# A change to a kernel

A Trainium2 kernel in raw Bass. Each change is traced through the code before it is run; then its result is given, and at the end why.

## The inputs

From the reference program:

~~~python
kernel_name = 'mk_seq_postln_d1_jaxref_r4_5884d6'
~~~

The reference program's inputs, by name, type and shape:

~~~text
L0_attn_x: float32 [4, 2048, 256]
L0_attn_W_in: float32 [256, 1024]
L0_attn_conv_w: float32 [512, 4]
L0_attn_conv_b: float32 [512]
L0_attn_W_x: float32 [512, 48]
L0_attn_W_dt: float32 [16, 512]
L0_attn_b_dt: float32 [512]
L0_attn_A_log: float32 [512, 16]
L0_attn_D: float32 [512]
L0_attn_W_out: float32 [512, 256]
L0_ffn_w_gate: int32 [768, 256]
L0_ffn_w_up: int32 [768, 256]
L0_ffn_w_down: int32 [256, 768]
~~~

## The kernel

This version passes the check below. Parts that the changes do not touch are left out, as marked.

~~~python
from contextlib import ExitStack
import concourse.bass as bass
from concourse import mybir
F32 = mybir.dt.float32
I32 = mybir.dt.int32
ALU = mybir.AluOpType
ACT = mybir.ActivationFunctionType
P = 128
T = 512
TT = T // P
KCONV = 4
HALO = KCONV - 1
LN_EPS = 1e-5
W_SCALE = 1.0 / 127.0
EXP_SET = "natural_log_exp_and_others"
SILU_SET = "silu_and_others"
FILL_AT = {"xin0": (0, 0), "xin1": (1, 2), "yt0": (4,), "yt1": (5,), "yt2": (6,), "xin2": (6, 7), "yt3": (7,),
           "xin3": (8, 8), "conv0": (9, 10, 10, 11), "conv1": (12, 12, 13, 14), "o0": (14, 14, 15, 15),
           "o1": (15, 16, 16, 16), "o2": (16, 17, 17, 17), "o3": (18, 18, 18, 18), "conv2": (19, 19, 20, 21),
           "conv3": (21, 22, 23, 23), "x1t0": (24,), "x1t1": (24,), "res0": (24, 25), "gate0": (26, 26),
           "gate1": (27, 28), "gate2": (28, 29), "gate3": (30, 30), "gate4": (31, 32), "gate5": (32, 33),
           "res1": (34, 34), "res2": (35, 36), "dtb": (36, 37, 38, 38), "res3": (39, 40), "ct": (40, 40, 40, 41),
           "dt0": (41,), "up0": (42, 42), "up1": (43, 44), "up2": (44, 45), "dt1": (46,), "up3": (46, 47),
           "up4": (48, 48), "up5": (49, 50), "dt2": (50,), "down0": (51, 51, 51, 52, 52, 52), "dt3": (53,),
           "down1": (53, 53, 54, 54, 54, 55), "down2": (55, 55, 55, 56, 56, 56), "down3": (57, 57, 57, 57, 58, 58)}
FILLS = list(FILL_AT)
FRONT = ("xin", "conv", "res", "dtb", "ct", "dt")
F_FILLS = [name for name in FILLS if name.rstrip("0123456789") in FRONT]
K_FILLS = [name for name in FILLS if name not in F_FILLS]
NF, NK = len(F_FILLS), len(K_FILLS)
F_AT = {name: n for n, name in enumerate(F_FILLS)}
K_AT = {name: n for n, name in enumerate(K_FILLS)}
FILL_BANKS, HT_BANKS = 3, 3
TURN_AT = (0, 0, 1, 2)
ACT_LAG, DVE_LAG, POOL_LAG = 3, 1, 5
def filled(names, beat, lag):
    return [name for name in names if FILL_AT[name][-1] == beat - lag]
STATS1 = FILL_AT["o3"][-1] + DVE_LAG
RSTD1, SHIFT1, NORM1 = STATS1 + ACT_LAG, STATS1 + 2, STATS1 + 2 + ACT_LAG
STATS2 = FILL_AT["down3"][-1] + DVE_LAG
RSTD2, SHIFT2, NORM2 = STATS2 + 1, STATS2 + 2, STATS2 + 3
SILU_U = FILL_AT["conv3"][-1] + ACT_LAG
SILU_G = FILL_AT["gate5"][-1] + ACT_LAG
SILU_Z = FILL_AT["res3"][-1] + ACT_LAG
AHEAD = 4
SILUS = sorted((SILU_U, SILU_Z, SILU_G))
DT_LAG = 3
GATE_Y = [FILL_AT[f"yt{m}"][-1] + DVE_LAG + POOL_LAG for m in range(4)]
TIMES_U = [min(60 + m, FILL_AT[f"dt{m}"][-1] + DT_LAG + POOL_LAG) for m in range(4)]
assert NORM2 < 64 and all(b - a > AHEAD + 1 for a, b in zip(SILUS, SILUS[1:]))
assert max(FILL_AT[f"dt{m}"][-1] for m in range(4)) + DT_LAG < 64
def mamba_swiglu(nc, x, x_t, w_in, conv_w, conv_b, w_x, w_dt, b_dt, a_log, d_skip, w_out, w_gate_t, w_up_t,
                 w_down_t, out):
    rows, DM = x.shape
    DI = w_out.shape[0]
    NS = a_log.shape[1]
    R = w_dt.shape[0]
    HID = w_down_t.shape[0]
    SEQ = 2048
    NCH = rows // T
    PER_SEQ = SEQ // T
    KK, DB, HB = DM // P, DI // P, HID // P
    NH = NS * DB
    NHT = NS * TT
    PIECE = 2
    NB = NS // PIECE
    assert NH == NHT and DB == TT == 4 and KK == 2 and HB == 6 and NS == 16 and R == 16
    DBU = 4
# ... lines 69 to 71 left out
    b_rows = nc.dram_tensor("b_rows", [NS, T], F32, kind="Internal").ap()
    with ExitStack() as ctx:
        def sb(name, shape, dt=F32):
            return ctx.enter_context(nc.sbuf_tensor(name, shape, dt))
        def bank(name):
            return ctx.enter_context(nc.psum_tensor(name, [P, T], F32))
        def sem(name):
            return ctx.enter_context(nc.semaphore(name))
        win_s = sb("win_s", [P, KK, 2 * DI])
        wx_s = sb("wx_s", [P, DB, 48])
        wc_s = sb("wc_s", [P, DB, NS])
        wdt_s = sb("wdt_s", [R + 1, DI])
        wout_s = sb("wout_s", [P, DB, DM])
        wg_s = sb("wg_s", [P, KK, HID])
        wu_s = sb("wu_s", [P, KK, HID])
        wd_s = sb("wd_s", [P, HB, DM])
        convw_s = sb("convw_s", [P, DB, KCONV])
        convb_s = sb("convb_s", [P, DB])
        a_s = sb("a_s", [P, DB, NS])
        d_s = sb("d_s", [P, DB])
        diag = sb("diag", [P, DB, KCONV, P])
# ... lines 93 to 98 left out
        delta = sb("delta", [P, 2, DB, T])
        du = sb("du", [P, 2, DB, T])
        xd = sb("xd", [48, T])
        ct = sb("ct", [P, 2, TT, NS])
        brep = sb("brep", [P, 2, PIECE, T])
        dbu = sb("dbu", [P, DBU, T])
        da_ahead = sb("da_ahead", [P, AHEAD, T])
        h = sb("h", [P, 2, DB, T])
        carry = sb("carry", [P, 2, NS, DB])
        acc = sb("acc", [P, 2, TT, DI])
        kb = sb("kb", [P, HB, T])
        xr = sb("xr", [P, 2, TT, DM])
        x1t = sb("x1t", [P, KK, T])
        bn = sb("bn", [P, TT, 6])
        mean_gap, mean2, sq = sb("mean_gap", [P, TT]), sb("mean2", [P, TT]), sb("sq", [P, TT])
        rstd = sb("rstd", [P, TT])
        nmr = sb("nmr", [P, TT])
        da = [bank(f"da{n}") for n in range(2)]
        ht = [bank(f"ht{n}") for n in range(HT_BANKS)]
        fill_banks = [bank(f"fill{n}") for n in range(FILL_BANKS)]
        win_loaded, conv_loaded, w_loaded = sem("win_loaded"), sem("conv_loaded"), sem("w_loaded")
        ident_zero, ident_ready, tiles_set = sem("ident_zero"), sem("ident_ready"), sem("tiles_set")
        diag_ready, a_exp, a_ready, w_ready = sem("diag_ready"), sem("a_exp"), sem("a_ready"), sem("w_ready")
        da_ready, dbu_ready, h_ready = sem("da_ready"), sem("dbu_ready"), sem("h_ready")
        ht_ready, acc_done = sem("ht_ready"), sem("acc_done")
        carry_saved, carry_reset = sem("carry_saved"), sem("carry_reset")
        xt_loaded, fp_ready, xin_ready = sem("xt_loaded"), sem("fp_ready"), sem("xin_ready")
        res_raw, conv_raw, u_ready, z_ready = sem("res_raw"), sem("conv_raw"), sem("u_ready"), sem("z_ready")
        xd_ready, ct_ready, softplus_step = sem("xd_ready"), sem("ct_ready"), sem("softplus_step")
        delta_ready, du_ready, b_written = sem("delta_ready"), sem("du_ready"), sem("b_written")
        b_loaded = [sem(f"b_loaded{n}") for n in range(2)]
        xr_loaded = [sem(f"xr_loaded{n}") for n in range(2)]
        kp_ready, skip_done = sem("kp_ready"), sem("skip_done")
        y_ready, res1_done, x1t_ready = sem("y_ready"), sem("res1_done"), sem("x1t_ready")
        gate_raw, gate_ready, hid_ready = sem("gate_raw"), sem("gate_ready"), sem("hid_ready")
        res2_done, bn_done, stats_ready = sem("res2_done"), sem("bn_done"), sem("stats_ready")
        stats_step = sem("stats_step")
        rstd_step, nmr_ready, x1_ready = sem("rstd_step"), sem("nmr_ready"), sem("x1_ready")
        o_ready, out_stored = sem("o_ready"), sem("out_stored")
        block = ctx.enter_context(nc.Block())
        def after(eng, semaphore, value):
            if not isinstance(value, int) or value > 0:
                eng.wait_ge(semaphore, value)
        def fill_bank(name):
            return fill_banks[FILLS.index(name) % FILL_BANKS]
        def ahead(beat):
            for start in SILUS:
                if start < beat <= start + AHEAD:
                    return beat - start - 1
            return None
        def steps(eng, step):
            step(0, 0, None)
            with eng.Fori(0, (NCH - 2) // 2) as j:
                step(2 * j + 1, 1, j)
                step(2 * j + 2, 0, j)
            step(NCH - 1, 1, None)
        @block.sync
        def _(sp):
            def load_xt(token):
                sp.dma_start(xt_s[:, :, :], xt_v[:, :, bass.ds(token, T)]).then_inc(xt_loaded, 16)
            def tokens(flat, start):
                return flat[bass.ds(start, T * DM)].rearrange("(t p d) -> p t d", p=P, t=TT)
            def load_x(c, par):
                sp.dma_start(xr[:, par, :, :], tokens(x_flat, c * (T * DM))).then_inc(xr_loaded[par], 16)
            def write_b(c):
                for half in range(2):
                    after(sp, b_loaded[half], 8 * NB * c)
                after(sp, xd_ready, 2 * c + 2)
                sp.dma_start(b_rows, xd[32:32 + NS, :]).then_inc(b_written, 16)
            def spread_b(c, p, later=0):
                if p == 0:
                    after(sp, b_written, c * 16 + 16 * (later + 1))
                else:
                    after(sp, dbu_ready, c * NH + (later * NH + (p - 1) * PIECE * DB))
                sp.dma_start(brep[:, p % 2, :, :],
                             b_rows[p * PIECE:(p + 1) * PIECE, :].partition_broadcast(P)).then_inc(b_loaded[p % 2], 16)
# ... lines 175 to 178 left out
            w_x_v = w_x.rearrange("(m p) n -> p m n", p=P)
            sp.dma_start(wx_s[:, :, 0:R], w_x_v[:, :, 0:R]).then_inc(w_loaded, 16)
            sp.dma_start(wx_s[:, :, 32:32 + NS], w_x_v[:, :, R:R + NS]).then_inc(w_loaded, 16)
            sp.dma_start(wc_s[:, :, :], w_x_v[:, :, R + NS:R + 2 * NS]).then_inc(w_loaded, 16)
            sp.dma_start(wdt_s[0:R, :], w_dt).then_inc(w_loaded, 16)
            sp.dma_start(wdt_s[R:R + 1, :], b_dt.rearrange("(a n) -> a n", a=1)).then_inc(w_loaded, 16)
            sp.dma_start(a_s[:, :, :], a_log.rearrange("(m p) n -> p m n", p=P)).then_inc(w_loaded, 16)
            sp.dma_start(d_s[:, :], d_skip).then_inc(w_loaded, 16)
            sp.dma_start(wout_s[:, :, :], w_out.rearrange("(m p) n -> p m n", p=P)).then_inc(w_loaded, 16)
            for tile, w in ((wg_s, w_gate_t), (wu_s, w_up_t), (wd_s, w_down_t)):
                sp.dma_start(tile[:, :, :].bitcast(I32), w.rearrange("(k p) n -> p k n", p=P)).then_inc(w_loaded, 16)
            load_x(0, 0)
            load_x(1, 1)
            after(sp, fp_ready, F_AT["res3"] + 1)
            load_xt(T)
            write_b(0)
            spread_b(0, 0)
            spread_b(0, 1)
            def step(i, par, j):
                first, last = [isinstance(i, int) and i == c for c in (0, NCH - 1)]
                for p in range(2, NB):
                    spread_b(i, p)
                if not last:
                    write_b(i + 1)
                    after(sp, dbu_ready, i * NH + (NB - 1) * PIECE * DB)
                    load_xt((i + 2) % NCH * T)
                    spread_b(i, 0, 1)
                    spread_b(i, 1, 1)
                if not first:
                    sp.wait_ge(o_ready, TT * i)
                    sp.dma_start(tokens(out_flat, (i - 1) * (T * DM)), xr[:, 1 - par, :, :]).then_inc(out_stored, 16)
                if not first and not last:
                    sp.wait_ge(out_stored, 16 * i)
                    load_x(i + 1, 1 - par)
            steps(sp, step)
            after(sp, o_ready, TT * NCH)
            sp.dma_start(tokens(out_flat, (NCH - 1) * T * DM), xr[:, (NCH - 1) % 2, :, :]).then_inc(out_stored, 16)
            sp.wait_ge(xt_loaded, 16 * (NCH + 1))
            sp.wait_ge(out_stored, 16 * NCH)
            sp.wait_ge(b_written, 16 * NCH)
        @block.tensor
        def _(pe):
            taken = {}
            for m in range(4):
                taken[f"xin{m}"] = (xin_ready, DB + 1, m + 2)
                taken[f"conv{m}"] = (conv_raw, DB, m + 1)
                taken[f"res{m}"] = (res_raw, DB, m + 1)
                taken[f"dt{m}"] = (delta_ready, DB, m + 1)
                taken[f"yt{m}"] = (skip_done, DB, m + 1)
                taken[f"o{m}"] = (res1_done, TT, m + 1)
                taken[f"down{m}"] = (res2_done, TT, TT + m + 1)
            taken["dtb"] = (xd_ready, 2, 2)
            taken["ct"] = (ct_ready, 1, 1)
            for k in range(KK):
                taken[f"x1t{k}"] = (x1t_ready, KK, k + 1)
            for m in range(HB):
                taken[f"gate{m}"] = (gate_raw, HB, m + 1)
                taken[f"up{m}"] = (hid_ready, HB, m + 1)
            def wait_bank(i, name):
                n, back_by, seen = FILLS.index(name), 0, False
                while True:
                    n -= FILL_BANKS
                    if n < 0:
                        n = max(k for k in range(len(FILLS)) if (k - n) % FILL_BANKS == 0)
                        back_by += 1
                        if isinstance(i, int) and i - back_by < -1:
                            return
                    front = FILLS[n] in F_FILLS
                    later = (1 if front else -1) - back_by
                    if isinstance(i, int) and not 0 <= i + later < NCH or not front and seen:
                        continue
                    s, per, count = taken[FILLS[n]]
                    pe.wait_ge(s, i * per + (later * per + count))
                    if front or not back_by:
                        return
                    seen = True
            def in_proj(c, name, m, k):
                if k == 0:
                    pe.wait_ge(xt_loaded, 16 * (c + 1))
                    wait_bank(c - 1, name)
                mm = nc.tensor.matmul(fill_bank(name)[:, :], win_s[:, k, m * P:(m + 1) * P], xt_s[:, k, :],
                                      start=(k == 0), stop=(k == KK - 1))
                if k == KK - 1:
                    mm.then_inc(fp_ready, 1)
            def conv(c, name, m, k):
                if k == 0:
                    pe.wait_ge(xin_ready, c * (DB + 1) + m + 2)
                    wait_bank(c - 1, name)
                mm = nc.tensor.matmul(fill_bank(name)[:, :], diag[:, m, k, :], xin[:, m, k:k + T],
                                      start=(k == 0), stop=(k == KCONV - 1))
                if k == KCONV - 1:
                    mm.then_inc(fp_ready, 1)
            def dt_b(c, par, m):
                if m == 0:
                    pe.wait_ge(u_ready, c + 1)
                    wait_bank(c - 1, "dtb")
                mm = nc.tensor.matmul(fill_bank("dtb")[0:48, :], wx_s[:, m, :], u[:, par, m, :],
                                      start=(m == 0), stop=(m == DB - 1))
                if m == DB - 1:
                    mm.then_inc(fp_ready, 1)
            def c_rows(c, par, t):
                if t == 0:
                    wait_bank(c - 1, "ct")
                for m in range(DB):
                    mm = nc.tensor.matmul(fill_bank("ct")[:, t * NS:(t + 1) * NS], u[:, par, m, t * P:(t + 1) * P],
                                          wc_s[:, m, :], start=(m == 0), stop=(m == DB - 1))
                if t == TT - 1:
                    mm.then_inc(fp_ready, 1)
            def dt_proj(c, name, m):
                pe.wait_ge(xd_ready, 2 * c + 1)
                wait_bank(c - 1, name)
                nc.tensor.matmul(fill_bank(name)[:, :], wdt_s[:, m * P:(m + 1) * P], xd[0:R + 1, :],
                                 start=True, stop=True).then_inc(fp_ready, 1)
            def turn_sum(c, name, par, m):
                pe.wait_ge(acc_done, (c + 1) * NHT)
                wait_bank(c + 1, name)
                for t in range(TT):
                    mm = nc.tensor.transpose(fill_bank(name)[:, t * P:(t + 1) * P],
                                             acc[:, par, t, m * P:(m + 1) * P], ident[:, :])
                mm.then_inc(kp_ready, 1)
            def out_proj(c, name, t, m):
                if m == 0:
                    pe.wait_ge(y_ready, (c + 1) * DB)
                    wait_bank(c + 1, name)
                mm = nc.tensor.matmul(fill_bank(name)[:, 0:DM], kb[:, m, t * P:(t + 1) * P], wout_s[:, m, :],
                                      start=(m == 0), stop=(m == DB - 1))
                if m == DB - 1:
                    mm.then_inc(kp_ready, 1)
            def turn_x1(c, name, par, k):
                pe.wait_ge(x1_ready, (c + 1) * TT)
                wait_bank(c + 1, name)
                for t in range(TT):
                    mm = nc.tensor.transpose(fill_bank(name)[:, t * P:(t + 1) * P],
                                             xr[:, par, t, k * P:(k + 1) * P], ident[:, :])
                mm.then_inc(kp_ready, 1)
            def hidden(c, name, w, n, k):
                if k == 0:
                    pe.wait_ge(x1t_ready, (c + 1) * KK)
                    wait_bank(c + 1, name)
                mm = nc.tensor.matmul(fill_bank(name)[:, :], w[:, k, n * P:(n + 1) * P], x1t[:, k, :],
                                      start=(k == 0), stop=(k == KK - 1))
                if k == KK - 1:
                    mm.then_inc(kp_ready, 1)
            def down(c, name, t, n):
                if n == 0:
                    pe.wait_ge(hid_ready, (c + 1) * HB)
                    wait_bank(c + 1, name)
                mm = nc.tensor.matmul(fill_bank(name)[:, 0:DM], kb[:, n, t * P:(t + 1) * P], wd_s[:, n, :],
                                      start=(n == 0), stop=(n == HB - 1))
                if n == HB - 1:
                    mm.then_inc(kp_ready, 1)
            def fill(i, par, beat, front, back):
                for name, beats in FILL_AT.items():
                    if not (front if name in F_FILLS else back):
# ... lines 333 to 361 left out
            def turn(i, q):
                n, t = q // TT, q % TT
                pe.wait_ge(h_ready, i * NH + (n + 1) * DB)
                after(pe, acc_done, i * NHT + ht_before(q) + 1)
                for m in range(DB):
                    mm = nc.tensor.transpose(ht[q % HT_BANKS][:, m * P:(m + 1) * P],
                                             h[:, n % 2, m, t * P:(t + 1) * P], ident[:, :])
                mm.then_inc(ht_ready, 1)
            def ht_before(q):
                return q - HT_BANKS if q >= HT_BANKS else max(p for p in range(NHT) if (p - q) % HT_BANKS == 0) - NHT
            def turns(i, beat):
                n = beat // TT - 1
                for t in range(TT):
                    if TURN_AT[t] == beat % TT:
                        turn(i - 1 if n < 0 else i, (NS - 1 if n < 0 else n) * TT + t)
# ... lines 377 to 382 left out
            def step(i, par, j):
                first, last = [isinstance(i, int) and i == c for c in (0, NCH - 1)]
                for beat in range(NH):
                    if not first or beat >= DB:
                        turns(i, beat)
                    fill(i, 1 - par, beat, not last, not first)
# ... lines 389 to 394 left out
        def _(act):
            def copy(dst, src):
                return nc.scalar.activation(dst, src, ACT.Copy)
            def front(c, par, beat, j):
                if beat == 0:
                    start = T + HALO * (j % 2) if j is not None and par == 0 else T
                    after(act, xin_ready, c * (DB + 1))
                    copy(xin[:, :, 0:HALO], xin[:, :, bass.ds(start, HALO)]).then_inc(xin_ready, 1)
                for name in filled(F_FILLS, beat, ACT_LAG):
                    m = int(name[-1]) if name[-1].isdigit() else 0
                    b = fill_bank(name)
                    act.wait_ge(fp_ready, c * NF + F_AT[name] + 1)
                    if name[:3] == "xin":
                        act.wait_ge(xin_ready, c * (DB + 1) + 1)
                        copy(xin[:, m, HALO:HALO + T], b[:, :]).then_inc(xin_ready, 1)
                    elif name[:3] == "res":
                        after(act, y_ready, (c - 2) * DB + m + 1)
                        copy(z[:, par, m, :], b[:, :]).then_inc(res_raw, 1)
                    elif name[:4] == "conv":
                        after(act, skip_done, (c - 2) * DB + m + 1)
                        nc.scalar.activation(u[:, par, m, :], b[:, :], ACT.Identity,
                                             bias=convb_s[:, m:m + 1]).then_inc(conv_raw, 1)
                    elif name == "dtb":
                        after(act, b_written, 16 * c)
                        copy(xd[0:R, :], b[0:R, :]).then_inc(xd_ready, 1)
                        copy(xd[32:32 + NS, :], b[32:32 + NS, :]).then_inc(xd_ready, 1)
                    elif name == "ct":
                        copy(ct[:, par, :, :], b[:, 0:TT * NS].rearrange("p (t n) -> p t n", n=NS))\
                            .then_inc(ct_ready, 1)
                    else:
                        d = delta[:, par, m, :]
                        done = (c * DB + m) * 3
                        nc.scalar.activation(d, b[:, :], ACT.Abs).then_inc(softplus_step, 1)
                        act.wait_ge(softplus_step, done + 1)
                        nc.scalar.activation(d, d, ACT.Exp, scale=-1.0).then_inc(softplus_step, 1)
                        act.wait_ge(softplus_step, done + 2)
                        nc.scalar.activation(d, d, ACT.Ln, bias=1.0).then_inc(softplus_step, 1)
            def silu_u(c, par):
                nc.scalar.preload_act_table_set(SILU_SET)
                act.wait_ge(conv_raw, (c + 1) * DB)
                nc.scalar.activation(u[:, par, :, :], u[:, par, :, :], ACT.Silu).then_inc(u_ready, 1)
                nc.scalar.preload_act_table_set(EXP_SET)
            def silu_g(c):
                nc.scalar.preload_act_table_set(SILU_SET)
                act.wait_ge(gate_raw, (c + 1) * HB)
                nc.scalar.activation(kb[:, :, :], kb[:, :, :], ACT.Silu).then_inc(gate_ready, 1)
                nc.scalar.preload_act_table_set(EXP_SET)
            def silu_z(c, par):
                nc.scalar.preload_act_table_set(SILU_SET)
                act.wait_ge(res_raw, (c + 1) * DB)
                nc.scalar.activation(z[:, par, :, :], z[:, par, :, :], ACT.Silu).then_inc(z_ready, 1)
                nc.scalar.preload_act_table_set(EXP_SET)
            def reciprocal_std(c, which):
                if which:
                    act.wait_ge(x1_ready, TT * (c + 1))
                elif isinstance(c, int):
                    after(act, o_ready, TT * c)
                act.wait_ge(stats_ready, 2 * c + which + 1)
                nc.scalar.activation(rstd[:, :], sq[:, :], ACT.Ln, bias=eps_s[:, 0:1], scale=1.0 / DM).then_inc(rstd_step, 1)
                act.wait_ge(rstd_step, 2 * (2 * c + which) + 1)
                nc.scalar.activation(rstd[:, :], rstd[:, :], ACT.Exp, scale=-0.5).then_inc(rstd_step, 1)
            def normalise(c, par, which, done):
                act.wait_ge(nmr_ready, 2 * c + which + 1)
                for t in range(TT):
                    nc.scalar.activation(xr[:, par, t, :], xr[:, par, t, :], ACT.Identity, bias=nmr[:, t:t + 1],
                                         scale=rstd[:, t:t + 1]).then_inc(done, 1)
            def back(c, par, beat):
                for name in filled(K_FILLS, beat, ACT_LAG):
                    n = int(name[-1])
                    b = fill_bank(name)
                    if name[:3] == "x1t":
                        act.wait_ge(kp_ready, c * NK + K_AT[name] + 1)
                        copy(x1t[:, n, :], b[:, :]).then_inc(x1t_ready, 1)
                    elif name[:4] == "gate":
                        act.wait_ge(kp_ready, c * NK + K_AT[name] + 1)
                        copy(kb[:, n, :], b[:, :]).then_inc(gate_raw, 1)
                for which, (rstd_at, norm_at, done) in enumerate(((RSTD1, NORM1, x1_ready), (RSTD2, NORM2, o_ready))):
                    if beat == rstd_at:
                        reciprocal_std(c, which)
                    if beat == norm_at:
                        normalise(c, par, which, done)
            def exp(i, par, beat):
                n, m = beat // DB, beat % DB
                if n == 0:
                    act.wait_ge(delta_ready, i * DB + m + 1)
                slot = ahead(beat)
                if slot is None:
# ... lines 482 to 491 left out
            nc.scalar.preload_act_table_set(EXP_SET)
            act.wait_ge(w_loaded, 16 * 11)
            nc.scalar.activation(a_s[:, :, :], a_s[:, :, :], ACT.Exp).then_inc(a_exp, 1)
            act.wait_ge(conv_loaded, 32)
            act.wait_ge(tiles_set, 5)
            for beat in range(NH):
                front(0, 0, beat, None)
                if beat == SILU_U:
                    silu_u(0, 0)
                if beat == SILU_Z:
                    silu_z(0, 0)
            act.wait_ge(a_ready, 1)
            def step(i, par, j):
                first, last = [isinstance(i, int) and i == c for c in (0, NCH - 1)]
                for beat in range(NH):
                    if ahead(beat) is None:
                        exp(i, par, beat)
                    if not first:
                        back(i - 1, 1 - par, beat)
                    if not last:
                        front(i + 1, 1 - par, beat, j)
                    if beat in SILUS:
                        for b in range(beat + 1, beat + 1 + AHEAD):
                            exp(i, par, b)
                    if beat == SILU_U and not last:
                        silu_u(i + 1, 1 - par)
                    if beat == SILU_Z and not last:
                        silu_z(i + 1, 1 - par)
                    if beat == SILU_G and not first:
                        silu_g(i - 1)
# ... lines 522 to 527 left out
        def _(pool):
            nc.gpsimd.memset(ident[:, :], 0.0).then_inc(ident_zero, 1)
            pool.wait_ge(ident_zero, 1)
            nc.gpsimd.affine_select(out=ident[:, :], in_=ident[:, :], compare_op=ALU.not_equal, fill=1.0, base=0,
                                    pattern=[[-1, P]], channel_multiplier=1).then_inc(ident_ready, 1)
            def times_u(c, par, m):
                if m == 0:
                    pool.wait_ge(u_ready, c + 1)
                pool.wait_ge(delta_ready, c * DB + m + 1)
                nc.gpsimd.tensor_tensor(du[:, par, m, :], delta[:, par, m, :], u[:, par, m, :], ALU.mult)\
                    .then_inc(du_ready, 1)
            def gate_y(c, par, m):
                if m == 0:
                    pool.wait_ge(z_ready, c + 1)
                pool.wait_ge(skip_done, c * DB + m + 1)
                nc.gpsimd.tensor_tensor(kb[:, m, :], kb[:, m, :], z[:, par, m, :], ALU.mult).then_inc(y_ready, 1)
            def times_b(i, par, beat):
                n, m = beat // DB, beat % DB
                if n == 0:
                    pool.wait_ge(du_ready, i * DB + m + 1)
                if n % PIECE == 0 and m == 0:
                    piece = n // PIECE
                    pool.wait_ge(b_loaded[piece % 2], 8 * NB * i + 16 * (piece // 2 + 1))
                after(pool, h_ready, i * NH + beat + 1 - DBU)
                nc.gpsimd.tensor_tensor(dbu[:, beat % DBU, :], du[:, par, m, :],
                                        brep[:, n // PIECE % 2, n % PIECE, :], ALU.mult).then_inc(dbu_ready, 1)
            for m in range(DB):
                times_u(0, 0, m)
            def step(i, par, j):
                first, last = [isinstance(i, int) and i == c for c in (0, NCH - 1)]
                for beat in range(NH):
                    times_b(i, par, beat)
                    if not first and beat in GATE_Y:
                        gate_y(i - 1, 1 - par, GATE_Y.index(beat))
                    if not last and beat in TIMES_U:
                        times_u(i + 1, 1 - par, TIMES_U.index(beat))
            steps(pool, step)
            for m in range(DB):
                gate_y(NCH - 1, (NCH - 1) % 2, m)
        @block.vector
        def _(dve):
            def front(c, par, beat):
                for name in filled(F_FILLS, beat, DT_LAG):
                    if name[:2] == "dt" and name != "dtb":
                        n, m = F_AT[name], int(name[-1])
                        dve.wait_ge(fp_ready, c * NF + n + 1)
                        dve.wait_ge(softplus_step, (c * DB + m + 1) * 3)
                        d = delta[:, par, m, :]
                        nc.vector.scalar_tensor_tensor(out=d, in0=fill_bank(name)[:, :], scalar=0.0, in1=d, op0=ALU.max,
                                                       op1=ALU.add).then_inc(delta_ready, 1)
            def residual(c, par, name, done):
                n, t = K_AT[name], int(name[-1])
                dve.wait_ge(kp_ready, c * NK + n + 1)
                nc.vector.tensor_tensor(xr[:, par, t, :], fill_bank(name)[:, 0:DM], xr[:, par, t, :], ALU.add)\
                    .then_inc(done, 1)
            def statistics(c, par, which, done):
                if which:
                    dve.wait_ge(nmr_ready, 2 * c + 1)
                for t in range(TT):
                    dve.wait_ge(done, (c + which) * TT + t + 1)
                    nc.vector.bn_stats(bn[:, t, :], xr[:, par, t, :]).then_inc(bn_done, 1)
                base = 4 * (2 * c + which)
                dve.wait_ge(bn_done, base + TT)
                nc.vector.tensor_tensor(mean_gap[:, :], bn[:, :, 1], bn[:, :, 4], ALU.subtract).then_inc(stats_step, 1)
                nc.vector.tensor_tensor(mean2[:, :], bn[:, :, 1], bn[:, :, 4], ALU.add).then_inc(stats_step, 1)
                nc.vector.tensor_tensor(sq[:, :], bn[:, :, 2], bn[:, :, 5], ALU.add).then_inc(stats_step, 1)
                dve.wait_ge(stats_step, base + 1)
                nc.vector.scalar_tensor_tensor(out=mean_gap[:, :], in0=mean_gap[:, :], scalar=DM / 4.0,
                                               in1=mean_gap[:, :], op0=ALU.mult, op1=ALU.mult).then_inc(stats_step, 1)
                dve.wait_ge(stats_step, base + 4)
                nc.vector.tensor_tensor(sq[:, :], sq[:, :], mean_gap[:, :], ALU.add).then_inc(stats_ready, 1)
            def shift(c, which):
                dve.wait_ge(rstd_step, 2 * (2 * c + which + 1))
                nc.vector.scalar_tensor_tensor(out=nmr[:, :], in0=mean2[:, :], scalar=-0.5, in1=rstd[:, :],
                                               op0=ALU.mult, op1=ALU.mult).then_inc(nmr_ready, 1)
            def back(c, par, beat):
                for name in filled(K_FILLS, beat, DVE_LAG):
                    n, m = K_AT[name], int(name[-1])
                    if name[:2] == "yt":
                        dve.wait_ge(kp_ready, c * NK + n + 1)
                        nc.vector.scalar_tensor_tensor(out=kb[:, m, :], in0=u[:, par, m, :], scalar=d_s[:, m:m + 1],
                                                       in1=fill_bank(name)[:, :], op0=ALU.mult, op1=ALU.add)\
                            .then_inc(skip_done, 1)
                    elif name[:2] == "up":
                        dve.wait_ge(gate_ready, c + 1)
                        dve.wait_ge(kp_ready, c * NK + n + 1)
                        nc.vector.tensor_tensor(kb[:, m, :], fill_bank(name)[:, :], kb[:, m, :], ALU.mult)\
                            .then_inc(hid_ready, 1)
                    elif name[0] == "o":
                        if m == 0:
                            dve.wait_ge(xr_loaded[par], 8 * (c - par) + 16)
                        residual(c, par, name, res1_done)
                    elif name[:4] == "down":
                        residual(c, par, name, res2_done)
                if beat == STATS1:
                    statistics(c, par, 0, res1_done)
                if beat == SHIFT1:
                    shift(c, 0)
                if beat == STATS2:
                    statistics(c, par, 1, res2_done)
                if beat == SHIFT2:
                    shift(c, 1)
            def scan(i, beat):
                n, m = beat // DB, beat % DB
                slot = ahead(beat)
                dve.wait_ge(da_ready, i * NH + beat + 1)
                dve.wait_ge(dbu_ready, i * NH + beat + 1)
                after(dve, ht_ready, i * NHT + (n - 1) * TT)
                after(dve, carry_saved, i * NS + n - 1)
                nc.vector.tensor_tensor_scan(h[:, n % 2, m, :], da[beat % 2][:, :] if slot is None
                                             else da_ahead[:, slot, :], dbu[:, beat % DBU, :],
                                             carry[:, 1, n, m:m + 1], ALU.mult, ALU.add).then_inc(h_ready, 1)
            def save_carry(i, n):
                dve.wait_ge(h_ready, i * NH + (n + 1) * DB)
                nc.vector.tensor_copy(carry[:, 1, n, :], h[:, n % 2, :, T - 1]).then_inc(carry_saved, 1)
            def sum_states(i, par, q):
                n, t = q // TT, q % TT
                g = i * NHT + q
                dve.wait_ge(ht_ready, g + 1)
                c_col = ct[:, par, t, n:n + 1]
                if n == 0:
                    dve.wait_ge(ct_ready, i + 1)
                    ins = nc.vector.tensor_scalar(acc[:, par, t, :], ht[q % HT_BANKS][:, :], c_col, None, ALU.mult)
                else:
                    dve.wait_ge(acc_done, g + 1 - TT)
                    ins = nc.vector.scalar_tensor_tensor(out=acc[:, par, t, :], in0=ht[q % HT_BANKS][:, :], scalar=c_col,
                                                         in1=acc[:, par, t, :], op0=ALU.mult, op1=ALU.add)
                ins.then_inc(acc_done, 1)
            nc.vector.memset(carry[:, :, :, :], 0.0).then_inc(tiles_set, 1)
            nc.vector.memset(xin[:, :, T:T + 2 * HALO], 0.0).then_inc(tiles_set, 1)
            nc.vector.memset(xd[0:32, :], 1.0).then_inc(tiles_set, 1)
            nc.vector.memset(wx_s[:, :, R:32], 0.0).then_inc(tiles_set, 1)
            nc.vector.memset(eps_s[:, :], LN_EPS).then_inc(tiles_set, 1)
            nc.vector.memset(bn[:, :, :], 0.0).then_inc(res2_done, TT)
            dve.wait_ge(res2_done, TT)
            dve.wait_ge(tiles_set, 5)
            dve.wait_ge(ident_ready, 1)
            dve.wait_ge(conv_loaded, 32)
            for m in range(DB):
                for k in range(KCONV):
                    nc.vector.tensor_scalar(diag[:, m, k, :], ident[:, :], convw_s[:, m, k:k + 1], None, ALU.mult)\
                        .then_inc(diag_ready, 1)
            dve.wait_ge(w_loaded, 16 * 11)
            for w in (wg_s, wu_s, wd_s):
                nc.vector.tensor_scalar(w[:, :, :], w[:, :, :].bitcast(I32), W_SCALE, None, ALU.mult)\
                    .then_inc(w_ready, 1)
            dve.wait_ge(a_exp, 1)
            nc.vector.tensor_scalar(a_s[:, :, :], a_s[:, :, :], -1.0, None, ALU.mult).then_inc(a_ready, 1)
            for beat in range(NH):
                front(0, 0, beat)
            def step(i, par, j):
                first = isinstance(i, int) and i == 0
                if not first:
                    save_carry(i - 1, NS - 1)
                if j is not None and par == 0:
                    dve.wait_ge(carry_saved, i * NS)
                    nc.vector.tensor_copy(carry[:, 1, :, :], carry[:, bass.ds((j + 1) % 2, 1), :, :])\
                        .then_inc(carry_reset, 1)
                    dve.wait_ge(carry_reset, j + 1)
                for beat in range(NH):
                    scan(i, beat)
                    if beat >= DB and beat % DB == 1:
                        save_carry(i, beat // DB - 1)
                    if beat > DB:
                        sum_states(i, par, beat - DB - 1)
                    elif not first:
                        sum_states(i - 1, 1 - par, NHT - DB - 1 + beat)
                    if not first:
                        back(i - 1, 1 - par, beat)
                    if not isinstance(i, int) or i < NCH - 1:
                        front(i + 1, 1 - par, beat)
            steps(dve, step)
            for q in range(NHT - DB - 1, NHT):
                sum_states(NCH - 1, (NCH - 1) % 2, q)
            for beat in range(NH):
                back(NCH - 1, (NCH - 1) % 2, beat)
def kernel(L0_attn_x, L0_attn_W_in, L0_attn_conv_w, L0_attn_conv_b, L0_attn_W_x, L0_attn_W_dt, L0_attn_b_dt,
# ... lines 705 to 721 left out
    args = [nc.dram_tensor(name, a.shape, mb.dt.from_np(a.dtype), kind="ExternalInput").ap()
            for name, a in arrays.items()]
    out = nc.dram_tensor("out", rows.shape, mb.dt.from_np(rows.dtype), kind="ExternalOutput").ap()
# ... lines 725 to 728 left out
~~~

## The check

Each version is built for the chip and then run in the instruction-level simulator with its race detector on. The run must end, and the outputs must be finite and agree with the reference within bounds. A version can fail by a data race, a semaphore race, a deadlock, NaN or inf, wrong values, a read of memory that it has not written, or a refusal by the build. The simulator fills memory that was never written with NaN and refuses most reads of bytes that still belong to an earlier tile.

## Change 1, to the kernel above

~~~diff
--- before.py
+++ after.py
@@ -2,6 +2,7 @@
 import concourse.bass as bass
 from concourse import mybir
 F32 = mybir.dt.float32
+F32R = mybir.dt.float32r
 I32 = mybir.dt.int32
 ALU = mybir.AluOpType
 ACT = mybir.ActivationFunctionType
@@ -12,17 +13,18 @@
 HALO = KCONV - 1
 LN_EPS = 1e-5
 W_SCALE = 1.0 / 127.0
+HIGH_BITS = -4096
 EXP_SET = "natural_log_exp_and_others"
 SILU_SET = "silu_and_others"
-FILL_AT = {"xin0": (0, 0), "xin1": (1, 2), "yt0": (4,), "yt1": (5,), "yt2": (6,), "xin2": (6, 7), "yt3": (7,),
-           "xin3": (8, 8), "conv0": (9, 10, 10, 11), "conv1": (12, 12, 13, 14), "o0": (14, 14, 15, 15),
-           "o1": (15, 16, 16, 16), "o2": (16, 17, 17, 17), "o3": (18, 18, 18, 18), "conv2": (19, 19, 20, 21),
-           "conv3": (21, 22, 23, 23), "x1t0": (24,), "x1t1": (24,), "res0": (24, 25), "gate0": (26, 26),
-           "gate1": (27, 28), "gate2": (28, 29), "gate3": (30, 30), "gate4": (31, 32), "gate5": (32, 33),
-           "res1": (34, 34), "res2": (35, 36), "dtb": (36, 37, 38, 38), "res3": (39, 40), "ct": (40, 40, 40, 41),
-           "dt0": (41,), "up0": (42, 42), "up1": (43, 44), "up2": (44, 45), "dt1": (46,), "up3": (46, 47),
-           "up4": (48, 48), "up5": (49, 50), "dt2": (50,), "down0": (51, 51, 51, 52, 52, 52), "dt3": (53,),
-           "down1": (53, 53, 54, 54, 54, 55), "down2": (55, 55, 55, 56, 56, 56), "down3": (57, 57, 57, 57, 58, 58)}
+FILL_AT = {"xin0": (0, 1), "xin1": (1, 2), "yt0": (4,), "yt1": (5,), "yt2": (6,), "xin2": (6, 7), "yt3": (8,),
+           "xin3": (8, 9), "conv0": (10, 10, 11, 12), "conv1": (13, 13, 14, 15), "o0": (15, 16, 16, 16),
+           "o1": (17, 17, 18, 18), "o2": (18, 19, 19, 19), "o3": (20, 20, 21, 21), "conv2": (21, 22, 23, 24),
+           "conv3": (24, 25, 26, 27), "x1t0": (27,), "x1t1": (28,), "res0": (28, 29), "res1": (30, 30),
+           "res2": (31, 32), "gate0": (32, 33), "gate1": (33, 34), "gate2": (34, 34), "gate3": (35, 35),
+           "gate4": (36, 36), "gate5": (37, 37), "dtb": (38, 38, 39, 40), "res3": (41, 41), "ct": (42, 42, 42, 42),
+           "dt0": (43,), "up0": (43, 44), "up1": (44, 45), "up2": (45, 45), "dt1": (46,), "up3": (47, 47),
+           "up4": (47, 48), "up5": (48, 49), "dt2": (49,), "down0": (50, 50, 51, 51, 51, 52), "dt3": (52,),
+           "down1": (53, 53, 54, 54, 54, 55), "down2": (55, 55, 56, 56, 56, 57), "down3": (57, 58, 58, 58, 59, 59)}
 FILLS = list(FILL_AT)
 FRONT = ("xin", "conv", "res", "dtb", "ct", "dt")
 F_FILLS = [name for name in FILLS if name.rstrip("0123456789") in FRONT]
@@ -37,12 +39,13 @@
     return [name for name in names if FILL_AT[name][-1] == beat - lag]
 STATS1 = FILL_AT["o3"][-1] + DVE_LAG
 RSTD1, SHIFT1, NORM1 = STATS1 + ACT_LAG, STATS1 + 2, STATS1 + 2 + ACT_LAG
+HIGH_AT = [FILL_AT[f"x1t{k}"][-1] + DVE_LAG + ACT_LAG for k in range(2)]
 STATS2 = FILL_AT["down3"][-1] + DVE_LAG
 RSTD2, SHIFT2, NORM2 = STATS2 + 1, STATS2 + 2, STATS2 + 3
 SILU_U = FILL_AT["conv3"][-1] + ACT_LAG
 SILU_G = FILL_AT["gate5"][-1] + ACT_LAG
-SILU_Z = FILL_AT["res3"][-1] + ACT_LAG
 AHEAD = 4
+SILU_Z = max(FILL_AT["res3"][-1] + ACT_LAG, SILU_G + AHEAD + 2)
 SILUS = sorted((SILU_U, SILU_Z, SILU_G))
 DT_LAG = 3
 GATE_Y = [FILL_AT[f"yt{m}"][-1] + DVE_LAG + POOL_LAG for m in range(4)]
@@ -82,8 +85,8 @@
         wc_s = sb("wc_s", [P, DB, NS])
         wdt_s = sb("wdt_s", [R + 1, DI])
         wout_s = sb("wout_s", [P, DB, DM])
-        wg_s = sb("wg_s", [P, KK, HID])
-        wu_s = sb("wu_s", [P, KK, HID])
+        wg_s = sb("wg_s", [P, KK, HID], F32R)
+        wu_s = sb("wu_s", [P, KK, HID], F32R)
         wd_s = sb("wd_s", [P, HB, DM])
         convw_s = sb("convw_s", [P, DB, KCONV])
         convb_s = sb("convb_s", [P, DB])
@@ -108,7 +111,7 @@
         acc = sb("acc", [P, 2, TT, DI])
         kb = sb("kb", [P, HB, T])
         xr = sb("xr", [P, 2, TT, DM])
-        x1t = sb("x1t", [P, KK, T])
+        x1t = sb("x1t", [P, 2, KK, T], F32R)
         bn = sb("bn", [P, TT, 6])
         mean_gap, mean2, sq = sb("mean_gap", [P, TT]), sb("mean2", [P, TT]), sb("sq", [P, TT])
         rstd = sb("rstd", [P, TT])
@@ -129,13 +132,16 @@
         b_loaded = [sem(f"b_loaded{n}") for n in range(2)]
         xr_loaded = [sem(f"xr_loaded{n}") for n in range(2)]
         kp_ready, skip_done = sem("kp_ready"), sem("skip_done")
-        y_ready, res1_done, x1t_ready = sem("y_ready"), sem("res1_done"), sem("x1t_ready")
+        y_ready, res1_done = sem("y_ready"), sem("res1_done")
+        high_cut, high_ready, low_ready = sem("high_cut"), sem("high_ready"), sem("low_ready")
         gate_raw, gate_ready, hid_ready = sem("gate_raw"), sem("gate_ready"), sem("hid_ready")
         res2_done, bn_done, stats_ready = sem("res2_done"), sem("bn_done"), sem("stats_ready")
         stats_step = sem("stats_step")
         rstd_step, nmr_ready, x1_ready = sem("rstd_step"), sem("nmr_ready"), sem("x1_ready")
         o_ready, out_stored = sem("o_ready"), sem("out_stored")
         block = ctx.enter_context(nc.Block())
+        def integers(n):
+            return acc[:, n, :, :].rearrange("p t d -> p (t d)")[:, 0:KK * HID].rearrange("p (k n) -> p k n", k=KK)
         def after(eng, semaphore, value):
             if not isinstance(value, int) or value > 0:
                 eng.wait_ge(semaphore, value)
@@ -185,8 +191,8 @@
             sp.dma_start(a_s[:, :, :], a_log.rearrange("(m p) n -> p m n", p=P)).then_inc(w_loaded, 16)
             sp.dma_start(d_s[:, :], d_skip).then_inc(w_loaded, 16)
             sp.dma_start(wout_s[:, :, :], w_out.rearrange("(m p) n -> p m n", p=P)).then_inc(w_loaded, 16)
-            for tile, w in ((wg_s, w_gate_t), (wu_s, w_up_t), (wd_s, w_down_t)):
-                sp.dma_start(tile[:, :, :].bitcast(I32), w.rearrange("(k p) n -> p k n", p=P)).then_inc(w_loaded, 16)
+            for tile, w in ((integers(0), w_gate_t), (integers(1), w_up_t), (wd_s[:, :, :], w_down_t)):
+                sp.dma_start(tile.bitcast(I32), w.rearrange("(k p) n -> p k n", p=P)).then_inc(w_loaded, 16)
             load_x(0, 0)
             load_x(1, 1)
             after(sp, fp_ready, F_AT["res3"] + 1)
@@ -230,7 +236,7 @@
             taken["dtb"] = (xd_ready, 2, 2)
             taken["ct"] = (ct_ready, 1, 1)
             for k in range(KK):
-                taken[f"x1t{k}"] = (x1t_ready, KK, k + 1)
+                taken[f"x1t{k}"] = (low_ready, KK, k + 1)
             for m in range(HB):
                 taken[f"gate{m}"] = (gate_raw, HB, m + 1)
                 taken[f"up{m}"] = (hid_ready, HB, m + 1)
@@ -313,10 +319,12 @@
                 mm.then_inc(kp_ready, 1)
             def hidden(c, name, w, n, k):
                 if k == 0:
-                    pe.wait_ge(x1t_ready, (c + 1) * KK)
+                    pe.wait_ge(high_ready, (c + 1) * KK)
+                    pe.wait_ge(low_ready, (c + 1) * KK)
                     wait_bank(c + 1, name)
-                mm = nc.tensor.matmul(fill_bank(name)[:, :], w[:, k, n * P:(n + 1) * P], x1t[:, k, :],
-                                      start=(k == 0), stop=(k == KK - 1))
+                for half in range(2):
+                    mm = nc.tensor.matmul(fill_bank(name)[:, :], w[:, k, n * P:(n + 1) * P], x1t[:, half, k, :],
+                                          start=(k == 0 and half == 0), stop=(k == KK - 1 and half == 1))
                 if k == KK - 1:
                     mm.then_inc(kp_ready, 1)
             def down(c, name, t, n):
@@ -462,12 +470,13 @@
                 for name in filled(K_FILLS, beat, ACT_LAG):
                     n = int(name[-1])
                     b = fill_bank(name)
-                    if name[:3] == "x1t":
+                    if name[:4] == "gate":
                         act.wait_ge(kp_ready, c * NK + K_AT[name] + 1)
-                        copy(x1t[:, n, :], b[:, :]).then_inc(x1t_ready, 1)
-                    elif name[:4] == "gate":
-                        act.wait_ge(kp_ready, c * NK + K_AT[name] + 1)
-                        copy(kb[:, n, :], b[:, :]).then_inc(gate_raw, 1)
+                        nc.scalar.activation(kb[:, n, :], b[:, :], ACT.Copy, scale=W_SCALE).then_inc(gate_raw, 1)
+                for k in range(KK):
+                    if beat == HIGH_AT[k]:
+                        act.wait_ge(high_cut, c * KK + k + 1)
+                        copy(x1t[:, 0, k, :], kb[:, HB - KK + k, :]).then_inc(high_ready, 1)
                 for which, (rstd_at, norm_at, done) in enumerate(((RSTD1, NORM1, x1_ready), (RSTD2, NORM2, o_ready))):
                     if beat == rstd_at:
                         reciprocal_std(c, which)
@@ -611,8 +620,16 @@
                     elif name[:2] == "up":
                         dve.wait_ge(gate_ready, c + 1)
                         dve.wait_ge(kp_ready, c * NK + n + 1)
-                        nc.vector.tensor_tensor(kb[:, m, :], fill_bank(name)[:, :], kb[:, m, :], ALU.mult)\
+                        nc.vector.scalar_tensor_tensor(out=kb[:, m, :], in0=fill_bank(name)[:, :], scalar=W_SCALE,
+                                                       in1=kb[:, m, :], op0=ALU.mult, op1=ALU.mult)\
                             .then_inc(hid_ready, 1)
+                    elif name[:3] == "x1t":
+                        dve.wait_ge(kp_ready, c * NK + n + 1)
+                        high, bits = kb[:, HB - KK + m, :], fill_bank(name)
+                        nc.vector.tensor_scalar(high.bitcast(I32), bits[:, :].bitcast(I32), HIGH_BITS, None,
+                                                ALU.bitwise_and).then_inc(high_cut, 1)
+                        dve.wait_ge(high_cut, c * KK + m + 1)
+                        nc.vector.tensor_tensor(x1t[:, 1, m, :], bits[:, :], high, ALU.subtract).then_inc(low_ready, 1)
                     elif name[0] == "o":
                         if m == 0:
                             dve.wait_ge(xr_loaded[par], 8 * (c - par) + 16)
@@ -668,9 +685,10 @@
                     nc.vector.tensor_scalar(diag[:, m, k, :], ident[:, :], convw_s[:, m, k:k + 1], None, ALU.mult)\
                         .then_inc(diag_ready, 1)
             dve.wait_ge(w_loaded, 16 * 11)
-            for w in (wg_s, wu_s, wd_s):
-                nc.vector.tensor_scalar(w[:, :, :], w[:, :, :].bitcast(I32), W_SCALE, None, ALU.mult)\
-                    .then_inc(w_ready, 1)
+            for n, w in enumerate((wg_s, wu_s)):
+                nc.vector.tensor_copy(w[:, :, :], integers(n).bitcast(I32)).then_inc(w_ready, 1)
+            nc.vector.tensor_scalar(wd_s[:, :, :], wd_s[:, :, :].bitcast(I32), W_SCALE, None, ALU.mult)\
+                .then_inc(w_ready, 1)
             dve.wait_ge(a_exp, 1)
             nc.vector.tensor_scalar(a_s[:, :, :], a_s[:, :, :], -1.0, None, ALU.mult).then_inc(a_ready, 1)
             for beat in range(NH):
~~~

### Trace

1. The hunks, in the diff's order.
- New names `F32R` and `HIGH_BITS = -4096`. `FILL_AT` is re-timed, and res1 and res2 move ahead of the gates.
- `HIGH_AT` is added. `SILU_Z` becomes a max with `SILU_G + AHEAD + 2`.
- `wg_s` and `wu_s` become F32R. `x1t` becomes `[P, 2, KK, T]` F32R.
- Semaphore `x1t_ready` goes; `high_cut`, `high_ready` and `low_ready` come. `integers(n)` views `acc`.
- SP loads the gate and up integers into `acc`.
- PE: `taken` for x1t uses `low_ready`; `hidden` runs two matmuls per k.
- ACT: the gate copy is scaled, and `kb[:, 4..5]` is copied to `x1t[:, 0]`.
- DVE: up is scaled, an x1t branch is added, and the weight conversion is changed.

2. Derived constants. o3 ends at 21, so STATS1 = 22, SHIFT1 = 24, RSTD1 = 25, NORM1 = 27. x1t0 and x1t1 end at 27 and 28, so HIGH_AT = [31, 32]. SILU_U = 27+3 = 30, SILU_G = 37+3 = 40, SILU_Z = max(44, 46) = 46. The gaps 10 and 6 both exceed 5. down3 ends at 59: STATS2 = 60, NORM2 = 63 < 64. dt3 ends at 52, and 55 < 64. All three conditions asserted hold.

3. List order and counts. The relative order of front names and of back names is unchanged in the ways that `F_AT` and `K_AT` count, and both lists keep their lengths. The positions are xin0 0, xin1 1, yt0 2, yt1 3, yt2 4, xin2 5, yt3 6, xin3 7, conv0 8, conv1 9, o0..o3 10–13, conv2 14, conv3 15, x1t0 16, x1t1 17, res0..res2 18–20, gate0..gate5 21–26, dtb 27, res3 28, ct 29, dt0 30, up0 31, up1 32, up2 33, dt1 34, up3 35, up4 36, up5 37, dt2 38, down0 39, dt3 40, down1 41, down2 42, down3 43. No name starts on an earlier beat than its predecessor ends.

4. Weight staging. `integers(n)` needs 2·768 = 1536 of the 4·512 = 2048 elements in `acc[:, n]`, so it fits. Eleven DMAs still increment `w_loaded`, and DVE waits `16 * 11` before `tensor_copy`. `w_ready` still gets three increments. Could `sum_states` overwrite `acc` early? The first `acc` write sits behind `ht_ready`, which PE raises only after waiting for a scan's `h_ready`, and that increment covers DVE's earlier `tensor_copy` reads. This closes for order on the printed lines; PE's wait on `w_ready` is in omitted text.

5. Operands of the split. `tensor_scalar` reads one PSUM operand as int32 and writes SBUF; both are 4-byte. The Trainium skill's page on DVE scalar operands and raw-bit mode says an immediate in bit-vector mode is a raw pattern, so -4096 clears 12 low bits. The subtraction has one PSUM input and one SBUF input, within the limit on the PSUM page. Both halves of `x1t` are written under F32R, as are the weights. Gate is scaled by `W_SCALE` in ACT and up by `W_SCALE` in DVE, replacing the earlier scaling of the weights. The arithmetic agrees.

6. Reuse of `kb[:, 4]` and `kb[:, 5]`. Does an earlier `down` still read them? DVE first waits `kp_ready` for x1t, which follows the earlier chunk's down3 on PE, and matmuls complete in order. Does gate4 overwrite them before the subtraction reads? Gate4's matmul waits `high_ready` and `low_ready` at (c+1)·2, and its copy waits on that matmul. Closed. The same two waits guard `x1t` reads; a rewrite of `x1t` follows the next chunk's x1t transposes, hence all earlier `hidden` matmuls.

7. Space. `x1t` grows by 2·512·4 = 4096 bytes per partition. Part of the allocations is omitted, so the total cannot be formed exactly; two extra semaphores are negligible.

8. Progress around the split. PE at gate0 (beat 32) waits `high_ready` from ACT beat 32. ACT there needs `high_cut` from DVE beat 29 and fp_ready for res0 from PE beat 29. DVE beat 29 needs x1t1 from PE beat 28, and `sum_states` q = 24, turned on PE beat 28. No cycle there.

9. Progress around dt and up. `dt0` is now (43,), and DVE takes it in `front` with `DT_LAG = 3`, so on beat 46. `up1` is (44, 45) and `up2` is (45, 45); with `DVE_LAG = 1` both are taken by `back` on beat 46. In DVE's `step` the order is `back(i - 1, 1 - par, beat)` and then `front(i + 1, 1 - par, beat)`. Does up2 depend on dt0?

10. Banks: up2 is 33 % 3 = 0 and dt0 is 30 % 3 = 0. `wait_bank(i, "up2")` steps n = 33 − 3 = 30, `back_by` = 0, a front name, later = 1. It emits `pe.wait_ge(delta_ready, i*4 + 4 + 1)` and returns. That value is reached only by the dt0 instruction of chunk i+1, since DVE's `front` is the only incrementer of `delta_ready`.

11. A middle trip, i = 1. PE does dt0 of chunk 2, then up0 and up1 of chunk 0, then up2's first matmul waits `delta_ready >= 9`. DVE on beat 46 scans, runs `sum_states` q = 41 (n = 10, t = 1, turned on PE beat 44, so available), then enters `back`. There up1 passes. up2 executes `dve.wait_ge(kp_ready, 0*NK + n + 1)`, which needs up2's second matmul. The increment to `delta_ready` 9 lies in `front` for beat 46, behind that wait in DVE's queue. PE waits for DVE and DVE waits for PE.

12. Can something else break it? Before beat 46, `delta_ready` has only reached 8 (chunks 0 and 1), so the wait is not already met. ACT finishing its softplus does not increment `delta_ready`. Part of `fill` is omitted, but any issue order needs up2's matmul behind its own bank wait. At i = 0 `back` does not run, and in the final step `wait_bank` skips the absent chunk, so those steps are unaffected. Before the change dt0 ended at 41 and was taken on beat 44, ahead of up2's beat 46.

13. Neighbours. up5 (37) follows dt1 (34): dt1 is taken on DVE beat 49, up5 on 50. down1 (41) follows dt2 (38): 52 against 56. Those are ordered; only dt0 and up2 collide on one beat.

14. Weighing. No race, value fault or illegal operand was established. The dt0/up2 cycle is met on every schedule in step 1. The forecast is a deadlock there.

Verdict before the run: it deadlocks (chance of passing: 4 in 100).

### Result

The version deadlocked.

~~~text
DeadlockException: Deadlock detected!
simulate(): machine quiescent with 16 timeline(s) still parked — deadlock:
  Core 0: DVE waits for PE, PE waits for DVE.
  The program has branches, so an instruction said to be still to come may never run.
  Core 0: DVE is stuck at I-6969 (TensorScalarPtr, kernel.py:623): kp_ready (Sem134) is 18 and must be >= 19. PE I-907 (Matmult, kernel.py:302) adds 1 on each pass of its loop, and PE is stuck in that loop at I-1477; 103 more instructions would add to it.
  Core 0: PE is stuck at I-1477 (Matmult, kernel.py:326): delta_ready (Sem127) is 8 and must be >= 9. DVE I-6982 (TensorScalarPtr, kernel.py:585) would add 1, but co
~~~

## Trying a fix

Steps 10 and 11 found it: DVE's unmet `kp_ready` 19 is `up2` of chunk 0; PE's unmet `delta_ready` 9 is `dt0` of chunk 2. The message is cut afterwards. DVE must take `dt0` before `up2`; ending `up2` on beat 46 does so, keeping `DT_LAG`.

~~~diff
--- before.py
+++ after.py
@@ -23,5 +23,5 @@
            "res2": (31, 32), "gate0": (32, 33), "gate1": (33, 34), "gate2": (34, 34), "gate3": (35, 35),
            "gate4": (36, 36), "gate5": (37, 37), "dtb": (38, 38, 39, 40), "res3": (41, 41), "ct": (42, 42, 42, 42),
-           "dt0": (43,), "up0": (43, 44), "up1": (44, 45), "up2": (45, 45), "dt1": (46,), "up3": (47, 47),
+           "dt0": (43,), "up0": (43, 44), "up1": (44, 45), "up2": (45, 46), "dt1": (46,), "up3": (47, 47),
            "up4": (47, 48), "up5": (48, 49), "dt2": (49,), "down0": (50, 50, 51, 51, 51, 52), "dt3": (52,),
            "down1": (53, 53, 54, 54, 54, 55), "down2": (55, 55, 56, 56, 56, 57), "down3": (57, 58, 58, 58, 59, 59)}
~~~

DVE now takes `dt0` on beat 46 and `up2` on 47. PE's wait on beat 45 needs only `up1` and `sum_states` q = 41, already turned on beat 44. `up4` waits for `up2` on DVE beat 47, before `up4` itself is due there on 49. List order, counts and space stay as they were. The other bank predecessors are taken in time; what remains is a value or race fault hidden behind the deadlock, in the split or in left-out lines. Chance of passing: 88 in 100.

The patched version passed the check.

The run confirms the cause and the one-line re-timing, and its pass also covers the values and races that the deadlock hid; the patched version was not run on a chip. The patch cures the fault and keeps the rest of change 1. In the forecast, "needs only `up1`" is false: `dt0` also waits for ACT's `softplus_step`, and the scan of beat 46, ahead of it in DVE's queue, waits for `da_ready` and `dbu_ready`. Calling `front` before `back` in DVE's `step` is another place, not run.

## Why change 1 failed

The code decides: a bank's next user starts only after the holder is taken, so an engine that takes both must issue the holder's take first. Before the change a two-beat gap between the takes gave that order; nothing else did. A chip would likely hang too (not run): the Trainium skill's page on PSUM calls the VectorE queue strict FIFO and says matmuls start in program order, so neither engine passes its wait.

The trace in hindsight. The forecast was right, for the reported cause. Steps 9 to 11 decided it, and their beats and semaphore counts hold. Step 11 is false in "which needs up2's second matmul": `hidden` now issues two matmuls for each k, so `up2` has four, and the last of them raises `kp_ready`. The cycle stands, because the bank wait is before the first.

Step 8 is inexact in "ACT there needs `high_cut` from DVE beat 29 and fp_ready for res0 from PE beat 29". In ACT's `step`, `back` precedes `front`, so on beat 32 the copy that raises `high_ready` is issued before the `fp_ready` wait for res0. `gate0` depends on res0 through its bank wait on `res_raw`, which the step leaves out. Its conclusion of no cycle stands.

Steps 4, 7 and 12 touched left-out text (`w_ready` on PE, some allocations, part of `fill`). The first run stopped before any output could be compared, so it left the values of the split and of the `acc` staging untested. The patched version keeps both and passes the check, which bears out steps 4 to 7 as far as the check tests them.

To carry over. When a fixed beat schedule is re-timed, recompute for each pair of successive users of a PSUM bank the beat on which the consumer takes each. If one engine takes both, check that it issues the take of the earlier bank holder first; where both fall on one beat, the order of the code within the beat decides.
